# A change to a kernel

A Trainium2 kernel in raw Bass. Each change is traced through the code before it is run; then its result is given, and at the end why.

## The inputs

The reference program's inputs, by name, type and shape:

~~~text
x: float32 [32, 64, 128]
ctx_1024: float32 [32, 1601, 128]
mask_BxS2_bf1: bool [32, 1601]
L0_xattn_self_out_w: float32 [128, 128]
L0_xattn_self_out_b: float32 [128]
L0_xattn_cross_in_w: float32 [384, 128]
L0_xattn_cross_in_b: float32 [384]
L0_xattn_cross_out_w: float32 [128, 128]
L0_xattn_cross_out_b: float32 [128]
L0_xattn_ln1_g: float32 [128]
L0_xattn_ln1_b: float32 [128]
L0_xattn_ln2_g: float32 [128]
L0_xattn_ln2_b: float32 [128]
L0_xattn_ln3_g: float32 [128]
L0_xattn_ln3_b: float32 [128]
L0_xattn_ffn_w1: float32 [512, 128]
L0_xattn_ffn_b1: float32 [512]
L0_xattn_ffn_w2: float32 [128, 512]
L0_xattn_ffn_b2: float32 [128]
L0_attn_Wq: float32 [128, 128]
L0_attn_Wk: float32 [128, 128]
L0_attn_Wv: float32 [128, 128]
L0_attn_Wo: float32 [128, 128]
L0_attn_fmq_w: float32 [16, 16]
L0_attn_fmq_b: float32 [16]
L0_attn_fmk_w: float32 [16, 16]
L0_attn_fmk_b: float32 [16]
L0_attn_rms_w: float32 [16]
L0_ffn_Wr: float32 [128, 8]
L0_ffn_br: float32 [8]
L0_ffn_W1: float32 [8, 128, 192]
L0_ffn_b1: float32 [8, 192]
L0_ffn_W2: float32 [8, 192, 128]
L0_ffn_b2: float32 [8, 128]
L1_xattn_Wq: float32 [1024, 128]
L1_xattn_Wkv: float32 [2048, 128]
L1_xattn_Wout: float32 [128, 1024]
L1_xattn_b_out: float32 [128]
L1_attn_wq: float32 [128, 128]
L1_attn_bq: float32 [128]
L1_attn_wk: float32 [128, 128]
L1_attn_bk: float32 [128]
L1_attn_wv: float32 [128, 128]
L1_attn_bv: float32 [128]
L1_attn_wg: float32 [128, 128]
L1_attn_bg: float32 [128]
L1_attn_wo: float32 [128, 128]
L1_attn_bo: float32 [128]
L1_attn_wd: float32 [16, 128]
L1_attn_bd: float32 [16]
L1_attn_gamma: float32 [128]
L1_attn_beta: float32 [128]
L1_ffn_Wr: float32 [128, 8]
L1_ffn_br: float32 [8]
L1_ffn_W1: float32 [8, 128, 512]
L1_ffn_b1: float32 [8, 512]
L1_ffn_W2: float32 [8, 128, 512]
L1_ffn_b2: float32 [8, 512]
L1_ffn_W3: float32 [8, 512, 128]
L1_ffn_b3: float32 [8, 128]
~~~

## The kernel

This version passes the check below. Parts that the changes do not touch are left out, as marked.

~~~python
from contextlib import ExitStack
import numpy as np
import concourse.bass as bass
from concourse import mybir
P = 128
B, L, D = 32, 64, 128
S = 1601
PAIRS = B // 2
G = 4
GROUPS = PAIRS // G
H = 16
HD = D // H
HP = H // 2
LH = 8
LD = D // LH
XD = 64
HR = 32
HV = HD + 1
STEPS = 7
E = 8
F0 = 512
F1 = 192
F2 = 512
U1 = E * F1 // P
FT = F2 // P
TOPU = 5
PAD = 8 - TOPU
EPS = 1e-5
BIG = 3.0e38
GONE = -1.0e30
# ... lines 31 to 38 left out
AX = mybir.AxisListType.X
STAGES = 9
def layout(items):
    at, n = {}, 0
    for name, w in items:
        at[name] = (n, w)
        n += w
# ... lines 46 to 52 stand in the diff
R_ITEMS = [("self_out_b", D), ("c_out_b", D), ("ln1_g", D), ("ln1_b", D), ("ln2_g", D), ("ln2_b", D),
           ("ln3_g", D), ("ln3_b", D), ("ffn_b2", D), ("rms", D), ("x_b", D), ("a_bv", D), ("a_bg", D),
           ("a_bo", D), ("a_g", D), ("a_b", D), ("br1", E), ("br2", E), ("a_bd", H)]
R_AT, R_N = layout(R_ITEMS)
C_ITEMS = [("ident", P), ("head8", H), ("head16", LH), ("stack", L), ("half", 2), ("avg64", P), ("avg512", P),
# ... lines 58 to 61 left out
def constants():
# ... lines 63 to 72 left out
    row = p % L
# ... lines 74 to 77 left out
    row = p % HR
# ... lines 79 to 105 left out
def build(nc, A, out, stages=STAGES):
    ctx = ExitStack()
    with ctx:
        c = Shared()
        c.nc, c.A, c.out = nc, A, out
        c.sem = lambda name: ctx.enter_context(nc.semaphore(name))
        sb = lambda name, shape, dt=F32: ctx.enter_context(nc.sbuf_tensor(name, shape, dt))
        c.ps = ctx.enter_context(nc.psum_tensor("banks", [P, 8, 512], F32))
        c.w = sb("weights", [P, W_N])
        c.r = sb("rows", [P, R_N])
        c.c = sb("consts", [P, C_N])
        c.x = sb("x", [P, PAIRS, D])
        c.y = sb("y", [P, PAIRS, D])
        c.xT = sb("xT", [P, PAIRS + 1, D])
        c.o = sb("o", [P, PAIRS, D])
        c.fold = sb("fold", [P, H, D])
        c.foldv = sb("foldv", [P, H, D])
        c.one = sb("one", [P, 1])
        c.dec = sb("minus_5_ln2", [P, 1])
# ... lines 125 to 130 stand in the diff
            s, n = W_AT[name]
            return c.w[:, s + a:s + (n if b is None else b)]
        def R(name):
            s, n = R_AT[name]
            return c.r[:, s:s + n]
        def C(name):
            s, n = C_AT[name]
            return c.c[:, s:s + n]
        c.W, c.R, c.C = W, R, C
        c.loaded = ctx.enter_context(nc.semaphore("inputs_loaded"))
        c.stored = ctx.enter_context(nc.semaphore("output_stored"))
# ... lines 142 to 144 left out
        for n, segment in enumerate(segments):
# ... lines 146 to 151 left out
            c.sem = new_sem
# ... lines 153 to 157 left out
def run_segment(c, parts, last):
    nc = c.nc
    before = []
    for m in parts:
        m.before, before = before, m.after
    with nc.Block() as block:
# ... lines 164 to 172 left out
        def _(sp):
# ... lines 174 to 180 left out
        def _(pe):
            run("pe", pe)
        @block.vector
        def _(dve):
            run("dve", dve)
        @block.scalar
        def _(act):
            run("act", act)
        @block.gpsimd
        def _(pool):
# ... lines 191 to 193 left out
        self.c, self.at = c, 0
    def f32(self, *shape):
        n = int(np.prod(shape))
        v = self.c.arena[:, self.at:self.at + n]
        self.at += n
        assert self.at <= self.c.ARENA, self.at
        if len(shape) > 1:
            names = "abcd"[:len(shape)]
            v = v.rearrange(f"p ({' '.join(names)}) -> p {' '.join(names)}", **dict(zip(names[1:], shape[1:])))
        return v
# ... lines 204 to 212 left out
def nth(g, j, per=G):
    return g * per + (j + 1)
def spread(ap, n, axis=2):
    if axis == 2:
        return ap.unsqueeze(2).to_broadcast([P, ap.shape[1], n])
    return ap.unsqueeze(1).to_broadcast([P, n, ap.shape[1]])
def setup(c):
    A = c.A
    m = Stage()
    constant = c.sem("constants_set")
    def sp(eng):
        eng.dma_start(c.w[:], A["weights"]).then_inc(c.loaded, 16)
        eng.dma_start(c.r[:], A["rows"]).then_inc(c.loaded, 16)
        eng.dma_start(c.c[:], A["consts"]).then_inc(c.loaded, 16)
        eng.dma_start(c.x[:], A["x"].rearrange("(i b) l d -> (b l) i d", b=2)).then_inc(c.loaded, 16)
    def pool(eng):
        eng.memset(c.xT[:, PAIRS, :], 0.0).then_inc(constant, 1)
# ... lines 230 to 237 stand in the diff
    dve.memset(c.spare[:, n:n + 1], 0.0)
    c.spared += 1
def wait_if(eng, sem, value):
    if value > 0:
        eng.wait_ge(sem, value)
class Norm:
    def __init__(self, c, k, name, affine=None):
        self.c, self.affine = c, affine
        self.stats = k.f32(G, 6)
        self.mv = k.f32(G, 2)
        self.rstd = k.f32(G, 1)
        self.s_stats, self.s_mv, self.s_rstd = (c.sem(f"{name}_{n}") for n in ("stats", "mean_var", "rstd"))
        self.log = k.f32(G)
        self.s_log = c.sem(f"{name}_log")
        self.ready = c.sem(f"{name}_ready")
        if affine:
            self.s_n, self.s_g = c.sem(f"{name}_normed"), c.sem(f"{name}_scaled")
    def dve(self, eng, g, src, dst, wait=None):
        for j in range(G):
            if wait:
                wait(j)
            eng.bn_stats(self.stats[:, j, :], src(j)).then_inc(self.s_stats, 1)
# ... lines 260 to 263 left out
        last = self.s_n if self.affine else self.ready
# ... lines 265 to 276 left out
    def act(self, eng, g):
        eng.wait_ge(self.s_mv, g * G + G)
        eng.activation(self.log, self.mv[:, :, 1], ACT.Ln, bias=self.c.eps[:, 0:1]).then_inc(self.s_log, 1)
        eng.wait_ge(self.s_log, g + 1)
        eng.activation(self.rstd[:, :, 0], self.log, ACT.Exp, scale=-0.5).then_inc(self.s_rstd, 1)
class Turn:
    def __init__(self, c, name):
        self.c = c
        self.ps, self.ready = c.sem(f"{name}_psum"), c.sem(f"{name}_ready")
    def pe(self, eng, g, src, bank, made):
        for j in range(G):
            eng.wait_ge(made, nth(g, j))
            eng.transpose(bank(j), src(j), self.c.C("ident")).then_inc(self.ps, 1)
    def act(self, eng, g, bank, dst, **kw):
        for j in range(G):
            eng.wait_ge(self.ps, nth(g, j))
            eng.activation(dst(j), bank(j), ACT.Identity if kw else ACT.Copy, **kw).then_inc(self.ready, 1)
# ... lines 294 to 296 left out
        self.spread = k.f32(G, 2, H * L)
# ... lines 298 to 366 left out
def self_attention(c):
    m = Stage()
    k = Carver(c)
    xn, xT = k.f32(G, D), k.f32(G, D)
    sc = k.f32(G, H, L + PAD)
    rest = k.f32(G, H, L + PAD)
    m8 = k.f32(G, H, 8)
    pr = k.f32(G, H * L)
    den, rden = k.f32(G, H), k.f32(G, H)
    on, oT, t = k.f32(G, D), k.f32(G, D), k.f32(G, D)
    pre, ln1 = Norm(c, k, "sa_pre"), Norm(c, k, "sa_ln1", ("ln1_g", "ln1_b"))
    turn, turno, turny = Turn(c, "sa_xT"), Turn(c, "sa_oT"), Turn(c, "sa_yT")
    mix = HeadMix(c, k, "sa")
    s = {n: c.sem(f"sa_{n}") for n in ("sentinels", "scores_copied", "top8", "marked", "shifted", "exps", "probs",
                                       "sums", "recips", "heads", "proj", "added", "biased", "y_kept")}
# ... lines 382 to 409 left out
                eng.tensor_reduce(den[:, j, :], heads(pr[:, j, :]), AX, ALU.add).then_inc(s["sums"], 1)
# ... lines 411 to 426 left out
    def pe(eng):
        for g in range(GROUPS):
            wait_if(eng, turny.ready, g * G)
            turn.pe(eng, g, rows(xn), A_, pre.ready)
            mix.pe_values(eng, g, rows(xT), turn.ready, c.C("ident"))
            mix.pe_scores(eng, g, rows(xT), turn.ready, None)
            mix.pe_turn(eng, g, rows(pr), s["probs"], s["scores_copied"])
            mix.pe_mix(eng, g)
            turno.pe(eng, g, rows(on), B_, s["heads"])
            for j in range(G):
                eng.wait_ge(turno.ready, nth(g, j))
                eng.matmul(A_(j), oT[:, j, :], c.W("self_out"), start=True, stop=True).then_inc(s["proj"], 1)
            turny.pe(eng, g, rows(on), B_, ln1.ready)
# ... lines 440 to 456 left out
    def pool(eng):
        for g in range(GROUPS):
            mix.pool_spread(eng, g, rows(xT), turn.ready)
            for j in range(G):
                eng.wait_ge(s["top8"], nth(g, j))
                eng.tensor_tensor(heads(pr[:, j, :]), sc[:, j, :, 0:L],
                                  m8[:, j, :, PAD:PAD + 1].to_broadcast([P, H, L]),
                                  ALU.subtract).then_inc(s["shifted"], 1)
            for j in range(G):
                eng.wait_ge(ln1.ready, nth(g, j))
                eng.tensor_copy(c.y[:, g * G + j, :], on[:, j, :]).then_inc(s["y_kept"], 1)
    m.engines = dict(pe=pe, dve=dve, act=act, pool=pool)
    m.after = [(turny.ready, PAIRS), (s["y_kept"], PAIRS)]
# ... lines 470 to 475 left out
    ctxT = k.f32(2, S)
# ... lines 477 to 480 left out
    pr = k.f32(4, 1024)
# ... lines 482 to 488 left out
    sem = lambda n: c.sem(f"x0_{n}")
# ... lines 490 to 769 left out
        eng.tensor_copy(unit, c.C("ident")).then_inc(unit_made, 1)
# ... lines 771 to 845 left out
    m.engines = dict(sp=sp, pool=pool, pe=pe, dve=dve, act=act)
    m.after = [(f_out, PAIRS * UNITS)]
    return m
def rows(buf):
    return lambda j: buf[:, j, :]
def feed_forward(c):
# ... lines 852 to 854 left out
    x2T, hT = k.f32(G * P), k.f32(F0 // P, G * P)
    ln2, ln3 = Norm(c, k, "ff_ln2", ("ln2_g", "ln2_b")), Norm(c, k, "ff_ln3", ("ln3_g", "ln3_b"))
    turn = Turn(c, "ff_xT")
# ... lines 858 to 878 left out
    def act(eng):
        for g in range(GROUPS):
            wait_if(eng, s["x_ready"], g * G)
            for j in range(G):
                eng.activation(oT[:, j, :], c.o[:, g * G + j, :], ACT.Identity,
                               bias=c.W("c_bv")).then_inc(s["o_copied"], 1)
            ln2.act(eng, g)
            turn.act(eng, g, B_, lambda j: x2T[:, j * P:(j + 1) * P])
            for f in range(F0 // P):
                eng.wait_ge(s["hidden_psum"], g * (F0 // P) + f + 1)
                eng.activation(hT[:, f, :], c.ps[:, f, :], ACT.Gelu, bias=c.W("ffn_b1", f, f + 1)).then_inc(s["hidden"], 1)
            ln3.act(eng, g)
# ... lines 891 to 909 left out
                eng.tensor_tensor(x, x, t[:, j, :], ALU.add).then_inc(s["x_ready"], 1)
    m.engines = dict(pe=pe, dve=dve, act=act)
    m.after = [(s["x_ready"], PAIRS)]
    return m
def linear_attention(c):
# ... lines 915 to 917 left out
    xn, xT = k.f32(G, D), k.f32(G, D)
    qf, kf, v = k.f32(G, 2, P), k.f32(G, 2, P), k.f32(G, D)
    qs = k.f32(G, 2, 2, LH * L)
    at = k.f32(G, LH * L)
    sq, on, oT = k.f32(G, D), k.f32(G, D), k.f32(G, D)
    ss, lg, rr = k.f32(G, LH), k.f32(G, LH), k.f32(G, LH)
    pre, turn, turno = Norm(c, k, "la_pre"), Turn(c, "la_xT"), Turn(c, "la_oT")
# ... lines 925 to 961 left out
    def act(eng):
# ... lines 963 to 968 left out
        for g in range(GROUPS):
            pre.act(eng, g)
            turn.act(eng, g, A_, rows(xT))
            for j in range(G):
                eng.wait_ge(s["proj"], nth(g, j))
                for dst, at_, b in ((qf, 0, "l_bq"), (kf, P, "l_bk")):
                    src = c.ps[:, 2 * j + 1, at_:at_ + P]
                    eng.activation(dst[:, j, 0, :], src, ACT.Exp, bias=c.W(b)).then_inc(s["features"], 1)
                    eng.activation(dst[:, j, 1, :], src, ACT.Exp, scale=-1.0,
                                   bias=nb[:, 0:1] if b == "l_bq" else nb[:, 1:2]).then_inc(s["features"], 1)
# ... lines 979 to 987 left out
    def pool(eng):
        for g in range(GROUPS):
            for j in range(G):
                for f in range(2):
                    eng.wait_ge(s["features"], g * 5 * G + 5 * j + 1 + f)
                    for b in range(2):
                        eng.tensor_tensor(qs[:, j, f, b, :].rearrange("p (h q) -> p h q", h=LH),
                                          spread(qf[:, j, f, b * L:(b + 1) * L], LH, 1), spread(c.C("head16"), L),
                                          ALU.mult).then_inc(s["spread"], 1)
    def dve(eng):
        for g in range(GROUPS):
            pre.dve(eng, g, lambda j: c.x[:, g * G + j, :], rows(xn))
            for j in range(G):
                eng.wait_ge(s["attn_psum"], nth(g, j))
                eng.tensor_tensor(at[:, j, :].rearrange("p (h q) -> p h q", h=LH),
                                  c.ps[:, 2 * j, :].rearrange("p (h q) -> p h q", h=LH),
                                  spread(c.C("causal"), LH, 1), ALU.mult).then_inc(s["attn"], 1)
            for j in range(G):
                eng.wait_ge(s["squares"], nth(g, j))
                eng.tensor_reduce(ss[:, j, :], heads(sq[:, j, :], LH), AX, ALU.add).then_inc(s["sums"], 1)
            eng.wait_ge(s["rstd"], g + 1)
            for j in range(G):
                eng.tensor_tensor(heads(on[:, j, :], LH), heads(B_(j), LH), spread(rr[:, j, :], LD),
                                  ALU.mult).then_inc(s["scaled"], 1)
            for j in range(G):
                eng.wait_ge(s["scaled"], nth(g, j))
                eng.tensor_tensor(on[:, j, :], on[:, j, :], c.R("rms"), ALU.mult).then_inc(s["heads"], 1)
            for j in range(G):
                eng.wait_ge(s["out_psum"], nth(g, j))
                x = c.x[:, g * G + j, :]
                eng.tensor_tensor(x, B_(j), x, ALU.add).then_inc(s["x_ready"], 1)
    m.engines = dict(pe=pe, dve=dve, act=act, pool=pool)
    m.after = [(s["x_ready"], PAIRS)]
    return m
def mixture(c, layer):
# ... lines 1023 to 1226 stand in the diff
def queries_1(c):
    m = Stage()
    k = Carver(c)
    w = k.f32(4, HP * D)
    xn = k.f32(G, D)
    pre, turn = Norm(c, k, "q1_pre"), Turn(c, "q1_xT")
    s = {n: c.sem(f"q1_{n}") for n in ("w_loaded", "fold_psum", "folded")}
    def sp(eng):
        eng.dma_start(w.rearrange("p a n -> p (a n)"), c.A["xw"]).then_inc(s["w_loaded"], 16)
    def pe(eng):
        eng.wait_ge(s["w_loaded"], 16)
        for a in range(2):
            if a == 1:
                eng.wait_ge(s["folded"], 4)
            for q in range(4):
                for h2 in range(2):
                    r = slice(h2 * XD, (h2 + 1) * XD)
                    for x in range(2):
                        hp = 2 * q + x
                        mm = eng.matmul(c.ps[:, 2 * q + h2, x * D:(x + 1) * D], w[r, 2 * a, hp * D:(hp + 1) * D],
                                        w[r, 2 * a + 1, hp * D:(hp + 1) * D], start=True, stop=True)
                mm.then_inc(s["fold_psum"], 1)
        eng.wait_ge(s["folded"], 8)
        for g in range(GROUPS):
            turn.pe(eng, g, rows(xn), lambda j: c.ps[:, 2 * j, 0:P], pre.ready)
    def act(eng):
        for a, dst in ((0, c.fold), (1, c.foldv)):
            for q in range(4):
                eng.wait_ge(s["fold_psum"], 4 * a + q + 1)
                eng.activation(dst[:, 4 * q:4 * q + 4, :].rearrange("p (x h) d -> p h x d", h=2),
                               c.ps[:, 2 * q:2 * q + 2, 0:2 * D].rearrange("p h (x d) -> p h x d", x=2),
                               ACT.Copy).then_inc(s["folded"], 1)
        for g in range(GROUPS):
            pre.act(eng, g)
            turn.act(eng, g, lambda j: c.ps[:, 2 * j, 0:P], lambda j: c.xT[:, g * G + j, :])
    def dve(eng):
        for g in range(GROUPS):
            pre.dve(eng, g, lambda j: c.x[:, g * G + j, :], rows(xn), wait=lambda j: wait_if(eng, turn.ready, g * G))
    m.engines = dict(sp=sp, pe=pe, dve=dve, act=act)
    m.after = [(turn.ready, PAIRS), (s["folded"], 8)]
    return m
def cross_attention_1(c):
    m = Stage()
    scale = XD ** -0.5
    T = HP
    TILES = B * T
    k = Carver(c)
    ctxT = k.f32(2, S)
# ... lines 1275 to 1277 left out
    sm = k.f32(4, S)
# ... lines 1279 to 1286 left out
    acc = k.f32(2, D)
    first_acc = k.f32(D)
    sem = lambda n: c.sem(f"x1_{n}")
    two = lambda n: [sem(f"{n}{i}") for i in range(2)]
    ctxT_loaded, mask_loaded, ctx_loaded = two("ctxT_loaded"), two("mask_loaded"), two("ctx_loaded")
    ctx_high, ctx_split, hidden = sem("ctx_high"), sem("ctx_split"), sem("mask_ready")
    q_ps, q_made, q_high, q_split = sem("q_psum"), sem("q_made"), sem("q_high"), sem("q_split")
    scored, taken = [sem("scores_a"), sem("scores_b")], [sem("scores_taken_a"), sem("scores_taken_b")]
    shift, exps = sem("shift_ready"), sem("probs_ready")
    t_ps, t_act, t_dve = sem("turned_psum"), sem("turned_by_act"), sem("turned_by_dve")
    mixed, u_made = sem("mixed_pair"), sem("mix_copied")
    bias_ready, y_ps, recips, y_added = sem("bias_ready"), sem("y_psum"), sem("recips"), sem("y_added")
    f_ps, out_made = sem("out_psum"), sem("out_made")
    chunks = [(0, 512), (512, 1024), (1024, 1536), (1536, S)]
    halves = [(0, 1024), (1024, S)]
# ... lines 1302 to 1304 left out
    def sp(eng):
# ... lines 1306 to 1316 left out
    def pool(eng):
        one = lambda n: c.one[:].to_broadcast([P, n])
        for bt in range(B):
            b = bt % 2
            eng.wait_ge(ctxT_loaded[b], bt // 2 * 16 + 16)
            wait_if(eng, scored[1], (bt - 1) * T)
            eng.tensor_tensor(ch[:, b, 0:S], ctxT[:, b, :], one(S), ALU.mult).then_inc(ctx_high, 1)
            eng.wait_ge(ctx_high, bt + 1)
            eng.tensor_tensor(cl[:, b, 0:S], ctxT[:, b, :], ch[:, b, 0:S], ALU.subtract).then_inc(ctx_split, 1)
            eng.wait_ge(mask_loaded[b], bt // 2 * 16 + 16)
            wait_if(eng, taken[1], (bt - 1) * T)
            eng.tensor_scalar(hide[:, b, :], mrow8[:, b, 0:S], -1.0, -GONE, ALU.add, ALU.mult).then_inc(hidden, 1)
            eng.wait_ge(q_made, bt * 2 + 2)
            eng.tensor_tensor(qh[:, b, :], qf, one(H * L), ALU.mult).then_inc(q_high, 1)
            eng.wait_ge(q_high, bt + 1)
            eng.tensor_tensor(ql[:, b, :], qf, qh[:, b, :], ALU.subtract).then_inc(q_split, 1)
    def pe(eng):
# ... lines 1334 to 1338 left out
        def scores(g, half):
            b, hp = g // T % 2, g % T
# ... lines 1341 to 1352 left out
        def turn(g, gr):
# ... lines 1354 to 1427 left out
        at = g % 2 * P
# ... lines 1429 to 1519 left out
    m.engines = dict(sp=sp, pool=pool, pe=pe, dve=dve, act=act)
    m.after = [(out_made, B)]
    return m
def rotary_attention(c):
# ... lines 1524 to 1526 left out
    xn, xT = k.f32(G, D), k.f32(G, D)
# ... lines 1528 to 1532 left out
    rs, ms = k.f32(G, H), k.f32(G, H)
    pre, turn, turno = Norm(c, k, "ra_pre"), Turn(c, "ra_xT"), Turn(c, "ra_oT")
# ... lines 1535 to 1585 left out
    def act(eng):
# ... lines 1587 to 1590 left out
        for g in range(GROUPS):
# ... lines 1592 to 1598 left out
            steps(eng, ["decay_p"], g, lambda j: eng.activation(dk[:, j, :], dk[:, j, :], ACT.Exp, scale=-8.0 * LN2,
                                                                bias=c.dec[:, 0:1]).then_inc(s["decay_x"], 1))
            steps(eng, ["decay_x"], g, lambda j: eng.activation(dk[:, j, :], dk[:, j, :], ACT.Ln, scale=-1.0,
                                                                bias=c.one[:, 0:1]).then_inc(s["decay"], 1))
            steps(eng, ["shifted"], g, lambda j: eng.activation(sc[:, j, :], sc[:, j, :], ACT.Exp).then_inc(s["exps"], 1))
# ... lines 1604 to 1611 left out
    def pool(eng):
        for g in range(GROUPS):
            mix.pool_spread(eng, g, rows(kT), s["qk"])
            def dist(j):
                for x in range(2):
                    eng.tensor_tensor(heads(dd[:, j, x * 512:(x + 1) * 512], LH), spread(c.C("dist"), LH, 1),
                                      spread(dk[:, j, x * LH:(x + 1) * LH], L), ALU.mult).then_inc(s["dist"], 1)
            steps(eng, ["decay"], g, dist)
    def dve(eng):
        for g in range(GROUPS):
            wait_if(eng, turno.ready, g * G)
            pre.dve(eng, g, lambda j: c.x[:, g * G + j, :], rows(xn))
            def biased(j):
# ... lines 1625 to 1665 left out
            steps(eng, ["exps"], g, lambda j: eng.tensor_reduce(den[:, j, :], heads(sc[:, j, :]), AX,
                                                                ALU.add).then_inc(s["sums"], 1))
            steps(eng, ["sums"], g, lambda j: eng.reciprocal(rden[:, j, :], den[:, j, :]).then_inc(s["recips"], 1))
# ... lines 1669 to 1672 left out
            steps(eng, ["recips"], g, attn)
            steps(eng, ["heads"], g, lambda j: eng.tensor_tensor(on[:, j, :], on[:, j, :], c.R("a_bv"),
                                                                 ALU.add).then_inc(s["attn"], 1))
            steps(eng, ["attn"], g, lambda j: eng.tensor_reduce(rs[:, j, :], heads(on[:, j, :]), AX,
                                                                ALU.add).then_inc(s["rowsum"], 1))
            steps(eng, ["mu_psum"], g, lambda j: eng.tensor_tensor(heads(on[:, j, :]), heads(on[:, j, :]),
                  spread(c.ps[:, 2 * j + 1, 0:H], HD), ALU.subtract).then_inc(s["centred"], 1))
            steps(eng, ["centred"], g, lambda j: eng.tensor_tensor(gz[:, j, :], on[:, j, :], on[:, j, :],
                                                                   ALU.mult).then_inc(s["sqs"], 1))
            steps(eng, ["sqs"], g, lambda j: eng.tensor_reduce(ms[:, j, :], heads(gz[:, j, :]), AX,
                                                               ALU.add).then_inc(s["sqsum"], 1))
            steps(eng, ["rstd"], g, lambda j: eng.tensor_tensor(heads(on[:, j, :]), heads(on[:, j, :]),
                  spread(rs[:, j, :], HD), ALU.mult).then_inc(s["normed"], 1))
            steps(eng, ["normed"], g, lambda j: eng.tensor_tensor(on[:, j, :], on[:, j, :], c.R("a_g"),
                                                                  ALU.mult).then_inc(s["g1"], 1))
            steps(eng, ["g1"], g, lambda j: eng.tensor_tensor(on[:, j, :], on[:, j, :], c.R("a_b"),
                                                              ALU.add).then_inc(s["g2"], 1))
            steps(eng, ["g2"], g, lambda j: eng.tensor_tensor(on[:, j, :], on[:, j, :], ge[:, j, :],
                                                              ALU.mult).then_inc(s["gated"], 1))
            def out(j):
                x = c.x[:, g * G + j, :]
                eng.tensor_tensor(x, B_(j), x, ALU.add).then_inc(s["x_ready"], 1)
            steps(eng, ["out_psum"], g, out)
    m.engines = dict(pe=pe, dve=dve, act=act, pool=pool)
    m.after = [(s["x_ready"], PAIRS)]
# ... lines 1698 to 1704 stand in the diff
    from concourse import mybir as _mybir
    from concourse.bass_utils import run_bass_kernel_spmd as _run
    v = {n: _np.asarray(a) for n, a in inputs.items()}
    f = _np.float32
    def rows_of(a, n=P):
        t = a.shape[0] // n
# ... lines 1711 to 1720 stand in the diff
            z[i * LD:(i + 1) * LD, i * LD:(i + 1) * LD] = a
        return z
    ciw, cib = v["L0_xattn_cross_in_w"], v["L0_xattn_cross_in_b"]
    kq = _np.zeros((P,), int)
    wq, bq = _np.zeros((P, 4, P), f), _np.zeros((P, 4), f)
    for rt in range(2):
        for s4 in range(4):
            for r2 in range(2):
                e = (8 * (s4 // 2) + 4 * rt + 2 * (s4 % 2) + r2) * HD
                at = L * rt + HD * r2
                kq[at + 2 * HD * s4:at + 2 * HD * s4 + HD] = e + _np.arange(HD)
                for part in range(3):
                    to = at + 2 * HD * part
                    wq[:, s4, to:to + HD] = ciw[e:e + HD].T
                    bq[to:to + HD, s4] = cib[e:e + HD]
    w = dict(self_out=v["L0_xattn_self_out_w"].T, c_wq=wq, c_wk=ciw[D + kq].T, c_wv=ciw[2 * D:].T,
             c_out=v["L0_xattn_cross_out_w"].T, ffn1=v["L0_xattn_ffn_w1"].T, ffn2=rows_of(v["L0_xattn_ffn_w2"].T),
# ... lines 1738 to 1745 stand in the diff
             l_bq=col(v["L0_attn_fmq_b"]), l_bk=col(v["L0_attn_fmk_b"]),
             a_bq=col(v["L1_attn_bq"]), a_bk=col(v["L1_attn_bk"]))
    r = dict(self_out_b="L0_xattn_self_out_b", c_out_b="L0_xattn_cross_out_b", ln1_g="L0_xattn_ln1_g",
             ln1_b="L0_xattn_ln1_b", ln2_g="L0_xattn_ln2_g", ln2_b="L0_xattn_ln2_b", ln3_g="L0_xattn_ln3_g",
             ln3_b="L0_xattn_ln3_b", ffn_b2="L0_xattn_ffn_b2", rms="L0_attn_rms_w", x_b="L1_xattn_b_out",
             a_bv="L1_attn_bv", a_bg="L1_attn_bg", a_bo="L1_attn_bo", a_g="L1_attn_gamma", a_b="L1_attn_beta",
             br1="L0_ffn_br", br2="L1_ffn_br", a_bd="L1_attn_bd")
    row = lambda a, n: _np.tile(a, n // a.shape[0])
    ctx = v["ctx_1024"]
    a = dict(
        x=v["x"], ctx=ctx, ctxT=_np.ascontiguousarray(ctx.transpose(0, 2, 1)),
        mask=v["mask_BxS2_bf1"].view(_np.uint8),
# ... lines 1758 to 1764 stand in the diff
                                                 v["L1_xattn_Wout"].T)], 1),
    )
    nc = _bacc.Bacc("TRN2", target_bir_lowering=False, num_devices=1)
    arrays, args = {}, {}
    for name in _INS:
        arr = _np.ascontiguousarray(a[name])
        arrays[f"in_{name}"] = arr
        args[name] = nc.dram_tensor(f"in_{name}", arr.shape, _mybir.dt.from_np(arr.dtype), kind="ExternalInput").ap()
# ... lines 1773 to 1776 left out
~~~

## The check

Each version is built for the chip and then run in the instruction-level simulator with its race detector on. The run must end, and the outputs must be finite and agree with the reference within bounds. A version can fail by a data race, a semaphore race, a deadlock, NaN or inf, wrong values, a read of memory that it has not written, or a refusal by the build. The simulator fills memory that was never written with NaN and refuses most reads of bytes that still belong to an earlier tile. The race detector takes semaphore waits and drains, with what follows from them, as order. Queue order serves between TensorE's matmuls and transposes, except in the row-tile case below; on another engine it does not order a compute instruction's write after an earlier compute instruction's read, whatever the distance. It also counts as data races, when nothing orders them, two engines on one PSUM bank and 32-partition quadrant, reads included; two matmuls from different row tiles of one tiling mode into one bank and quadrant; and two Pool instructions in which different Q7 cores both read or both write the same 16 partitions, the cores being counted from each operand's start partition. A wait on an engine's compute instruction covers its earlier compute instructions. Most reads of SBUF or PSUM bytes last written under another tensor's name are refused, padding included.

## Change 1, to the kernel above

~~~diff
--- before.py
+++ after.py
@@ -46,7 +46,7 @@
     return at, n
 W_ITEMS = [("self_out", D), ("c_wq", 4 * P), ("c_wk", P), ("c_wv", D), ("c_out", D), ("ffn1", F0), ("ffn2", F0),
            ("l_wq", D), ("l_wk", D), ("l_wv", D), ("l_wo", D), ("l_fq", D), ("l_fk", D),
-           ("r1", E), ("r2", E), ("m1_b1", U1), ("m1_b2", D), ("m2_b1", E * FT), ("m2_b2", E * FT), ("m2_b3", D),
+           ("r1", E), ("r2", E), ("m1_b1", U1), ("m2_b1", E * FT), ("m2_b2", E * FT),
            ("a_wq", D), ("a_wqT", D), ("a_wk", D), ("a_wkT", D), ("a_wv", D), ("a_wg", D), ("a_wo", D), ("a_wd", H),
            ("c_bq", 4), ("c_bk", 1), ("c_bv", 1), ("ffn_b1", F0 // P), ("l_bq", 1), ("l_bk", 1), ("a_bq", 1), ("a_bk", 1)]
 W_AT, W_N = layout(W_ITEMS)
@@ -125,6 +125,7 @@
         c.spare = sb("spare", [P, 64])
         c.spared = 0
         c.eps = sb("eps", [P, 1])
+        c.power = sb("minus_half", [P, 1])
         c.ARENA = 33000
         c.arena = sb("arena", [P, c.ARENA])
         def W(name, a=0, b=None):
@@ -230,8 +231,9 @@
         eng.memset(c.one[:], 1.0).then_inc(constant, 1)
         eng.memset(c.dec[:], -5.0 * LN2).then_inc(constant, 1)
         eng.memset(c.eps[:], EPS).then_inc(constant, 1)
+        eng.memset(c.power[:], -0.5).then_inc(constant, 1)
     m.engines = dict(sp=sp, pool=pool)
-    m.after = [(c.loaded, 64), (constant, 4)]
+    m.after = [(c.loaded, 64), (constant, 5)]
     return m
 def settle(c, dve):
     n = c.spared % 64
@@ -1023,204 +1025,206 @@
     m = Stage()
     nm = f"m{layer}"
     k = Carver(c)
+    N = PAIRS
     if layer == 1:
-        w1, w2 = k.f32(E * F1), k.f32(U1 * D)
+        w1, w2, w3 = k.f32(E * F1), None, k.f32(2 * E * D)
         units, bias, router, row = U1, "m1_b1", "r1", "br1"
+        need = lambda e: [(3 * e // 2, 2 * e), (3 * e // 2 + 1, 2 * e + 1)]
     else:
         w1, w2, w3 = k.f32(E * F2), k.f32(E * F2), k.f32(E * FT * D)
         units, bias, router, row = E * FT, "m2_b1", "r2", "br2"
-    xn, xT = k.f32(G, D), k.f32(G * P)
-    lg, nm_, ex, sm, rs = k.f32(G, E), k.f32(G, 1), k.f32(G, E), k.f32(G, 1), k.f32(G, 1)
+        need = lambda e: [(e * FT + f, e * FT + f) for f in range(FT)]
+    bo = k.f32(G * D)
+    xn = k.f32(N, D)
+    stats, mv, var, rstd = k.f32(N, 6), k.f32(N, 2), k.f32(N), k.f32(N)
+    lg, ex, sm, rs = k.f32(N, E), k.f32(N, E), k.f32(N), k.f32(N)
     NS = 6
-    pr, rest, m8 = k.f32(G, E + NS), k.f32(G, E + NS), k.f32(G, 8)
-    comb, combT = k.f32(G, E), k.f32(G, P)
+    pr, rest, m8 = k.f32(N, E + NS), k.f32(N, E + NS), k.f32(N, 8)
+    comb, combT = k.f32(N, E), k.f32(P)
     NH = 4
     hT = k.f32(NH, G * P)
     gate = k.f32(2, G * P) if layer == 2 else None
-    acc = k.f32(G, D)
-    pre, turn = Norm(c, k, f"{nm}_pre"), Turn(c, f"{nm}_xT")
-    names = ["w_loaded", "sentinels", "logits", "biased", "max", "exps", "recips", "probs", "top8", "marked", "chosen",
-             "comb", "combT_psum", "combT", "bias_psum", "acc", "out_psum", "x_ready", "gate"]
+    names = ["w_loaded", "sentinels", "stats", "mean_var", "var", "rstd", "normed", "turned_psum", "xT", "logits", "biased",
+             "max", "shifted", "exps", "sums", "recips", "probs", "top8", "marked", "chosen", "comb", "combT_psum", "combT",
+             "bias_psum", "bias_added", "hidden_psum", "gate", "hidden", "out_psum", "out_added"]
     s = {n: c.sem(f"{nm}_{n}") for n in names}
-    hp = [c.sem(f"{nm}_hidden_psum{i}") for i in range(2)]
-    hr = [c.sem(f"{nm}_hidden{i}") for i in range(NH)]
     A = c.A
-    nw = 2 if layer == 1 else 3
-    def parts(e):
-        if layer == 2:
-            return [(e * FT + f, 0, P) for f in range(FT)]
-        a = e * F1
-        return [(a // P, 0, P), (a // P + 1, 0, P // 2)] if a % P == 0 else [(a // P, P // 2, P // 2), (a // P + 1, 0, P)]
+    last_use = {u: e for e in range(E) for u, _ in need(e)}
+    xT = lambda g: c.xT[:, g * G:(g + 1) * G, :].rearrange("p i d -> p (i d)")
     def sp(eng):
-        eng.dma_start(w1, A[f"{nm}w1"]).then_inc(s["w_loaded"], 16)
-        eng.dma_start(w2, A[f"{nm}w2"]).then_inc(s["w_loaded"], 16)
-        if layer == 2:
-            eng.dma_start(w3, A["m2w3"]).then_inc(s["w_loaded"], 16)
-    LG = lambda j: c.ps[:, 1, j * E:(j + 1) * E]
-    CT = lambda j: c.ps[0:E, 2, j * P:(j + 1) * P]
-    BI = lambda j: c.ps[:, 3, j * P:(j + 1) * P]
-    uses = [[u for u in range(units) if u % NH == q] for q in range(NH)]
-    last_use = {}
-    first_use = {}
-    for e in range(E):
-        for u, _, _ in parts(e):
-            last_use[u] = e
-            first_use.setdefault(u, e)
+        for w, name in (((w1, "m1w1"), (w3, "m1w2"), (bo, "m1bo")) if layer == 1 else
+                        ((w1, "m2w1"), (w2, "m2w2"), (w3, "m2w3"), (bo, "m2bo"))):
+            eng.dma_start(w, A[name]).then_inc(s["w_loaded"], 16)
+    nw = 3 if layer == 1 else 4
     def pe(eng):
+        for g in range(GROUPS):
+            for j in range(G):
+                i = g * G + j
+                eng.wait_ge(s["normed"], i + 1)
+                mm = eng.transpose(c.ps[:, g, j * P:(j + 1) * P], xn[:, i, :], c.C("ident"))
+            mm.then_inc(s["turned_psum"], 1)
+        for g in range(GROUPS):
+            eng.wait_ge(s["xT"], g + 1)
+            for j in range(G):
+                i = g * G + j
+                mm = eng.matmul(c.ps[:, 6, i * E:(i + 1) * E], c.xT[:, i, :], c.W(router), start=True, stop=True)
+        mm.then_inc(s["logits"], 1)
         eng.wait_ge(s["w_loaded"], 16 * nw)
-        for g in range(GROUPS):
-            wait_if(eng, s["x_ready"], g * G)
-            turn.pe(eng, g, rows(xn), lambda j: c.ps[:, 4 + j, 0:P], pre.ready)
-            eng.wait_ge(turn.ready, g * G + G)
-            for j in range(G):
-                mm = eng.matmul(LG(j), xT[:, j * P:(j + 1) * P], c.W(router), start=True, stop=True)
-            mm.then_inc(s["logits"], 1)
-            for j in range(G):
-                eng.wait_ge(s["comb"], nth(g, j))
-                mm = eng.transpose(CT(j), comb[:, j, :], c.C("ident"))
-            mm.then_inc(s["combT_psum"], 1)
-            eng.wait_ge(s["combT"], g + 1)
-            for j in range(G):
-                mm = eng.matmul(BI(j), combT[0:E, j, :], c.W("m1_b2" if layer == 1 else "m2_b3")[0:E, :], start=True, stop=True)
-            mm.then_inc(s["bias_psum"], 1)
-            eng.wait_ge(s["acc"], g * (E + 1) * G + G)
-            def hidden(u):
-                w = slice(u * P, (u + 1) * P)
-                if layer == 1:
-                    bk = u % 2
-                    wait_if(eng, hr[(u - 2) % NH], prev_count(g, u, 2))
-                    eng.matmul(c.ps[:, bk, :], w1[:, w], xT, start=True, stop=True).then_inc(hp[bk], 1)
-                else:
-                    bk = 2 * (u % 2)
-                    wait_if(eng, hr[(u - 2) % NH], prev_count(g, u, 2))
-                    eng.matmul(c.ps[:, bk, :], w1[:, w], xT, start=True, stop=True)
-                    eng.matmul(c.ps[:, bk + 1, :], w2[:, w], xT, start=True, stop=True).then_inc(hp[u % 2], 1)
-            def prev_count(g, u, back):
-                v = u - back
-                per = len(uses[v % NH])
-                return g * per + v // NH + 1 if v >= 0 else g * per
-            done = 0
+        def hidden(g, u):
+            n = g * units + u
+            w = slice(u * P, (u + 1) * P)
+            wait_if(eng, s["hidden"], n - 1)
+            if layer == 1:
+                eng.matmul(c.ps[:, n % 2, :], w1[:, w], xT(g), start=True, stop=True).then_inc(s["hidden_psum"], 1)
+            else:
+                bk = 2 * (n % 2)
+                eng.matmul(c.ps[:, bk, :], w1[:, w], xT(g), start=True, stop=True)
+                eng.matmul(c.ps[:, bk + 1, :], w2[:, w], xT(g), start=True, stop=True).then_inc(s["hidden_psum"], 1)
+        def results(g, e):
+            n = g * E + e
+            wait_if(eng, s["out_added"], n - 1)
+            eng.wait_ge(s["hidden"], g * units + need(e)[-1][0] + 1)
+            for j in range(G):
+                for x, (u, wo) in enumerate(need(e)):
+                    mm = eng.matmul(c.ps[:, 4 + e % 2, j * P:(j + 1) * P], hT[:, (g * units + u) % NH, j * P:(j + 1) * P],
+                                    w3[:, wo * D:(wo + 1) * D], start=x == 0, stop=x == len(need(e)) - 1)
+            mm.then_inc(s["out_psum"], 1)
+        def biases(g):
+            if g == 0:
+                eng.wait_ge(s["comb"], 1)
+                eng.transpose(c.ps[:, 7, 0:P], comb.rearrange("p i e -> p (i e)"), c.C("ident")).then_inc(s["combT_psum"], 1)
+                eng.wait_ge(s["combT"], 1)
+            else:
+                eng.wait_ge(s["bias_added"], g)
+            r = slice(g * G * E, (g + 1) * G * E)
+            eng.matmul(c.ps[:, 6, :], combT[r, :], bo[r, :], start=True, stop=True).then_inc(s["bias_psum"], 1)
+        ahead = 0
+        for g in range(GROUPS):
             for e in range(E):
-                need = max(u for u, _, _ in parts(e))
-                while done <= min(need + 1, units - 1):
-                    hidden(done)
-                    done += 1
-                for u, _, _ in parts(e):
-                    eng.wait_ge(hr[u % NH], g * len(uses[u % NH]) + u // NH + 1)
-                if e >= 2:
-                    eng.wait_ge(s["acc"], g * (E + 1) * G + G * (e - 1) + G)
-                ps = parts(e)
-                for j in range(G):
-                    for n, (u, r0, nr) in enumerate(ps):
-                        wo = w2 if layer == 1 else w3
-                        mm = eng.matmul(c.ps[:, 4 + e % 2, j * P:(j + 1) * P], hT[r0:r0 + nr, u % NH, j * P:(j + 1) * P],
-                                        wo[r0:r0 + nr, u * D:(u + 1) * D], start=n == 0, stop=n == len(ps) - 1)
-                mm.then_inc(s["out_psum"], 1)
-    def free_hidden(eng, g, u):
-        v = u - NH
+                while ahead < GROUPS * units and ahead <= g * units + need(e)[-1][0] + 1:
+                    hidden(ahead // units, ahead % units)
+                    ahead += 1
+                results(g, e)
+                if e == 1:
+                    biases(g)
+    def free_hidden(eng, n):
+        v = n - NH
         if v >= 0:
-            eng.wait_ge(s["out_psum"], g * E + last_use[v] + 1)
-        else:
-            wait_if(eng, s["out_psum"], g * E)
+            eng.wait_ge(s["out_psum"], v // units * E + last_use[v % units] + 1)
     def act(eng):
         for g in range(GROUPS):
-            pre.act(eng, g)
-            turn.act(eng, g, lambda j: c.ps[:, 4 + j, 0:P], lambda j: xT[:, j * P:(j + 1) * P])
-            for j in range(G):
-                eng.wait_ge(s["max"], nth(g, j))
-                eng.activation(ex[:, j, :], lg[:, j, :], ACT.Exp, bias=nm_[:, j, :],
-                               accum_out=sm[:, j, :]).then_inc(s["exps"], 1)
-            eng.wait_ge(s["combT_psum"], g + 1)
-            eng.activation(combT[0:E, :, :], c.ps[0:E, 2, :].rearrange("p (j n) -> p j n", j=G), ACT.Copy).then_inc(s["combT"], 1)
-            for u in range(units):
-                per2 = units // 2
-                eng.wait_ge(hp[u % 2], g * per2 + u // 2 + 1)
-                if layer == 1:
-                    free_hidden(eng, g, u)
-                    eng.activation(hT[:, u % NH, :], c.ps[:, u % 2, :], ACT.Gelu,
-                                   bias=c.W(bias, u, u + 1)).then_inc(hr[u % NH], 1)
-                else:
-                    if u >= 2:
-                        eng.wait_ge(hr[(u - 2) % NH], g * len(uses[0]) + (u - 2) // NH + 1)
-                    eng.activation(gate[:, u % 2, :], c.ps[:, 2 * (u % 2), :], ACT.Silu,
-                                   bias=c.W(bias, u, u + 1)).then_inc(s["gate"], 1)
+            eng.wait_ge(s["turned_psum"], g + 1)
+            eng.activation(xT(g), c.ps[:, g, :], ACT.Copy).then_inc(s["xT"], 1)
+        eng.wait_ge(s["shifted"], 1)
+        eng.activation(ex.rearrange("p i e -> p (i e)"), lg.rearrange("p i e -> p (i e)"), ACT.Exp).then_inc(s["exps"], 1)
+        def weights():
+            eng.wait_ge(s["combT_psum"], 1)
+            eng.activation(combT, c.ps[:, 7, 0:P], ACT.Copy).then_inc(s["combT"], 1)
+        for n in range(GROUPS * units):
+            u = n % units
+            if n == need(1)[-1][0] + 2:
+                weights()
+            eng.wait_ge(s["hidden_psum"], n + 1)
+            if layer == 1:
+                free_hidden(eng, n)
+                eng.activation(hT[:, n % NH, :], c.ps[:, n % 2, :], ACT.Gelu, bias=c.W(bias, u, u + 1)).then_inc(s["hidden"], 1)
+            else:
+                wait_if(eng, s["hidden"], n - 1)
+                eng.activation(gate[:, n % 2, :], c.ps[:, 2 * (n % 2), :], ACT.Silu,
+                               bias=c.W(bias, u, u + 1)).then_inc(s["gate"], 1)
+    def pool(eng):
+        eng.wait_ge(s["mean_var"], N)
+        eng.tensor_tensor(var, mv[:, :, 1], c.eps[:].to_broadcast([P, N]), ALU.add).then_inc(s["var"], 1)
+        eng.wait_ge(s["var"], 1)
+        eng.tensor_tensor(rstd, var, c.power[:].to_broadcast([P, N]), ALU.pow).then_inc(s["rstd"], 1)
     def dve(eng):
         eng.memset(pr[:, :, E:E + NS], BIG).then_inc(s["sentinels"], 1)
-        for g in range(GROUPS):
-            pre.dve(eng, g, lambda j: c.x[:, g * G + j, :], rows(xn))
-            eng.wait_ge(s["logits"], g + 1)
-            for j in range(G):
-                eng.tensor_tensor(lg[:, j, :], LG(j), c.R(row), ALU.add).then_inc(s["biased"], 1)
-            for j in range(G):
-                eng.wait_ge(s["biased"], nth(g, j))
-                eng.tensor_reduce(nm_[:, j, :], lg[:, j, :], AX, ALU.max, negate=True).then_inc(s["max"], 1)
-            if layer == 1:
-                for j in range(G):
-                    eng.wait_ge(s["exps"], nth(g, j))
-                    eng.reciprocal(rs[:, j, :], sm[:, j, :]).then_inc(s["recips"], 1)
-                for j in range(G):
-                    eng.wait_ge(s["recips"], nth(g, j))
-                    eng.tensor_scalar(pr[:, j, 0:E], ex[:, j, :], rs[:, j, :], None, ALU.mult).then_inc(s["probs"], 1)
-            else:
-                for j in range(G):
-                    eng.tensor_copy(pr[:, j, 0:E], lg[:, j, :]).then_inc(s["probs"], 1)
-            for j in range(G):
-                eng.wait_ge(s["sentinels"], 1)
-                eng.wait_ge(s["probs"], nth(g, j))
-                settle(c, eng)
-                eng.max(m8[:, j, :], pr[:, j, :]).then_inc(s["top8"], 1)
-            for j in range(G):
-                eng.wait_ge(s["top8"], nth(g, j))
-                settle(c, eng)
-                eng.match_replace(rest[:, j, :], m8[:, j, :], pr[:, j, :], GONE).then_inc(s["marked"], 1)
-            if layer == 1:
-                for j in range(G):
-                    eng.wait_ge(s["marked"], nth(g, j))
-                    eng.scalar_tensor_tensor(out=comb[:, j, :], in0=rest[:, j, 0:E], scalar=GONE / 2, in1=pr[:, j, 0:E],
-                                             op0=ALU.is_le, op1=ALU.mult).then_inc(s["comb"], 1)
-            else:
-                for j in range(G):
-                    eng.wait_ge(s["marked"], nth(g, j))
-                    eng.wait_ge(s["exps"], nth(g, j))
-                    eng.scalar_tensor_tensor(out=ex[:, j, :], in0=rest[:, j, 0:E], scalar=GONE / 2, in1=ex[:, j, :],
-                                             op0=ALU.is_le, op1=ALU.mult).then_inc(s["chosen"], 1)
-                for j in range(G):
-                    eng.wait_ge(s["chosen"], nth(g, j))
-                    eng.tensor_reduce(rs[:, j, :], ex[:, j, :], AX, ALU.add).then_inc(s["recips"], 1)
-                for j in range(G):
-                    eng.wait_ge(s["recips"], g * 2 * G + j + 1)
-                    eng.reciprocal(sm[:, j, :], rs[:, j, :]).then_inc(s["recips"], 1)
-                for j in range(G):
-                    eng.wait_ge(s["recips"], g * 2 * G + G + j + 1)
-                    eng.tensor_scalar(comb[:, j, :], ex[:, j, :], sm[:, j, :], None, ALU.mult).then_inc(s["comb"], 1)
-            eng.wait_ge(s["bias_psum"], g + 1)
-            for j in range(G):
-                eng.tensor_tensor(acc[:, j, :], BI(j), c.x[:, g * G + j, :], ALU.add).then_inc(s["acc"], 1)
-            def results(e):
-                eng.wait_ge(s["out_psum"], g * E + e + 1)
-                for j in range(G):
-                    eng.wait_ge(s["acc"], g * (E + 1) * G + e * G + j + 1)
-                    eng.scalar_tensor_tensor(out=acc[:, j, :], in0=c.ps[:, 4 + e % 2, j * P:(j + 1) * P],
-                                             scalar=comb[:, j, e:e + 1], in1=acc[:, j, :], op0=ALU.mult,
-                                             op1=ALU.add).then_inc(s["acc"], 1)
-            if layer == 2:
-                for u in range(units):
-                    if u % FT == 2 and u // FT >= 1:
-                        results(u // FT - 1)
-                    eng.wait_ge(s["gate"], g * units + u + 1)
-                    free_hidden(eng, g, u)
-                    eng.scalar_tensor_tensor(out=hT[:, u % NH, :], in0=c.ps[:, 2 * (u % 2) + 1, :],
-                                             scalar=c.W("m2_b2", u, u + 1), in1=gate[:, u % 2, :], op0=ALU.add,
-                                             op1=ALU.mult).then_inc(hr[u % NH], 1)
-                results(E - 1)
-            else:
-                for e in range(E):
-                    results(e)
-            for j in range(G):
-                eng.wait_ge(s["acc"], g * (E + 1) * G + E * G + j + 1)
-                eng.tensor_scalar(c.x[:, g * G + j, :], acc[:, j, :], 1.0, None, ALU.mult).then_inc(s["x_ready"], 1)
-    m.engines = dict(sp=sp, pe=pe, dve=dve, act=act)
-    m.after = [(s["x_ready"], PAIRS)]
+        for i in range(N):
+            eng.bn_stats(stats[:, i, :], c.x[:, i, :]).then_inc(s["stats"], 1)
+        for i in range(N):
+            eng.wait_ge(s["stats"], i + 1)
+            settle(c, eng)
+            eng.bn_aggr(mv[:, i, :], stats[:, i, :]).then_inc(s["mean_var"], 1)
+        eng.wait_ge(s["rstd"], 1)
+        for i in range(N):
+            eng.tensor_scalar(xn[:, i, :], c.x[:, i, :], mv[:, i, 0:1], rstd[:, i:i + 1], ALU.subtract,
+                              ALU.mult).then_inc(s["normed"], 1)
+        eng.wait_ge(s["logits"], 1)
+        eng.tensor_tensor(lg, c.ps[:, 6, 0:N * E].rearrange("p (i e) -> p i e", e=E),
+                          c.R(row).unsqueeze(1).to_broadcast([P, N, E]), ALU.add).then_inc(s["biased"], 1)
+        eng.wait_ge(s["biased"], 1)
+        if layer == 2:
+            eng.tensor_copy(pr[:, :, 0:E], lg).then_inc(s["probs"], 1)
+        eng.tensor_reduce(sm, lg, AX, ALU.max).then_inc(s["max"], 1)
+        eng.wait_ge(s["max"], 1)
+        eng.tensor_tensor(lg, lg, spread(sm, E), ALU.subtract).then_inc(s["shifted"], 1)
+        eng.wait_ge(s["exps"], 1)
+        if layer == 1:
+            eng.tensor_reduce(rs, ex, AX, ALU.add).then_inc(s["sums"], 1)
+            eng.wait_ge(s["sums"], 1)
+            eng.reciprocal(sm, rs).then_inc(s["recips"], 1)
+            eng.wait_ge(s["recips"], 1)
+            eng.tensor_tensor(pr[:, :, 0:E], ex, spread(sm, E), ALU.mult).then_inc(s["probs"], 1)
+        eng.wait_ge(s["sentinels"], 1)
+        eng.wait_ge(s["probs"], 1)
+        settle(c, eng)
+        for i in range(N):
+            last = eng.max(m8[:, i, :], pr[:, i, :])
+        last.then_inc(s["top8"], 1)
+        eng.wait_ge(s["top8"], 1)
+        settle(c, eng)
+        for i in range(N):
+            last = eng.match_replace(rest[:, i, :], m8[:, i, :], pr[:, i, :], GONE)
+        last.then_inc(s["marked"], 1)
+        eng.wait_ge(s["marked"], 1)
+        if layer == 1:
+            eng.scalar_tensor_tensor(out=comb, in0=rest[:, :, 0:E], scalar=GONE / 2, in1=pr[:, :, 0:E], op0=ALU.is_le,
+                                     op1=ALU.mult).then_inc(s["comb"], 1)
+        else:
+            eng.scalar_tensor_tensor(out=ex, in0=rest[:, :, 0:E], scalar=GONE / 2, in1=ex, op0=ALU.is_le,
+                                     op1=ALU.mult).then_inc(s["chosen"], 1)
+            eng.wait_ge(s["chosen"], 1)
+            eng.tensor_reduce(rs, ex, AX, ALU.add).then_inc(s["sums"], 1)
+            eng.wait_ge(s["sums"], 1)
+            eng.reciprocal(sm, rs).then_inc(s["recips"], 1)
+            eng.wait_ge(s["recips"], 1)
+            eng.tensor_tensor(comb, ex, spread(sm, E), ALU.mult).then_inc(s["comb"], 1)
+        eng.wait_ge(s["comb"], 1)
+        def results(g, e):
+            n = g * E + e
+            eng.wait_ge(s["out_psum"], n + 1)
+            wait_if(eng, s["out_added"], n)
+            if e == 2:
+                eng.wait_ge(s["bias_added"], g + 1)
+            for j in range(G):
+                i = g * G + j
+                x = c.x[:, i, :]
+                last = eng.scalar_tensor_tensor(out=x, in0=c.ps[:, 4 + e % 2, j * P:(j + 1) * P], scalar=comb[:, i, e:e + 1],
+                                                in1=x, op0=ALU.mult, op1=ALU.add)
+            last.then_inc(s["out_added"], 1)
+            if e == 1:
+                eng.wait_ge(s["bias_psum"], g + 1)
+                eng.wait_ge(s["out_added"], n + 1)
+                x = c.x[:, g * G:(g + 1) * G, :].rearrange("p i d -> p (i d)")
+                eng.tensor_tensor(x, c.ps[:, 6, :], x, ALU.add).then_inc(s["bias_added"], 1)
+        for g in range(GROUPS):
+            for e in range(E):
+                if layer == 2:
+                    for f in range(FT):
+                        n = g * units + e * FT + f
+                        if f == 2 and n > 2:
+                            results((n - FT) // units, e - 1 if e else E - 1)
+                        eng.wait_ge(s["gate"], n + 1)
+                        free_hidden(eng, n)
+                        eng.scalar_tensor_tensor(out=hT[:, n % NH, :], in0=c.ps[:, 2 * (n % 2) + 1, :],
+                                                 scalar=c.W("m2_b2", n % units, n % units + 1), in1=gate[:, n % 2, :],
+                                                 op0=ALU.add, op1=ALU.mult).then_inc(s["hidden"], 1)
+                else:
+                    results(g, e)
+        if layer == 2:
+            results(GROUPS - 1, E - 1)
+    m.engines = dict(sp=sp, pe=pe, dve=dve, act=act, pool=pool)
+    m.after = [(s["out_added"], GROUPS * E), (s["bias_added"], GROUPS)]
     return m
 def mixture_0(c):
     return mixture(c, 1)
@@ -1698,7 +1702,7 @@
     return m
 def mixture_1(c):
     return mixture(c, 2)
-_INS = ["x", "ctxT", "ctx", "mask", "weights", "rows", "consts", "m1w1", "m1w2", "m2w1", "m2w2", "m2w3", "xw"]
+_INS = ["x", "ctxT", "ctx", "mask", "weights", "rows", "consts", "m1w1", "m1w2", "m1bo", "m2w1", "m2w2", "m2w3", "m2bo", "xw"]
 def kernel(**inputs):
     import numpy as _np
     import concourse.bacc as _bacc
@@ -1711,10 +1715,17 @@
         return a.reshape(t, n, -1).transpose(1, 0, 2).reshape(n, -1)
     def col(a):
         return a.reshape(-1, 1) if a.shape[0] == P else _np.tile(a, P // a.shape[0]).reshape(-1, 1)
-    def top(a):
-        z = _np.zeros((P, a.shape[1]), f)
-        z[:a.shape[0]] = a
-        return z
+    def per_item(a):
+        z = _np.zeros((GROUPS, G, E, G, D), f)
+        for j in range(G):
+            z[:, j, :, j, :] = a
+        return z.reshape(P, G * D)
+    def halves(a):
+        z = _np.zeros((E, 2 * P, D), f)
+        for e in range(E):
+            at = e * F1 % P
+            z[e, at:at + F1] = a[e]
+        return rows_of(z.reshape(E * 2 * P, D))
     def blocks(a):
         z = _np.zeros((P, P), f)
         for i in range(LH):
@@ -1738,8 +1749,8 @@
              l_wq=v["L0_attn_Wq"], l_wk=v["L0_attn_Wk"], l_wv=v["L0_attn_Wv"].T, l_wo=v["L0_attn_Wo"].T,
              l_fq=blocks(v["L0_attn_fmq_w"].T), l_fk=blocks(v["L0_attn_fmk_w"].T),
              r1=v["L0_ffn_Wr"], r2=v["L1_ffn_Wr"], m1_b1=rows_of(v["L0_ffn_b1"].reshape(-1, 1)),
-             m1_b2=top(v["L0_ffn_b2"]), m2_b1=rows_of(v["L1_ffn_b1"].reshape(-1, 1)),
-             m2_b2=rows_of(v["L1_ffn_b2"].reshape(-1, 1)), m2_b3=top(v["L1_ffn_b3"]),
+             m2_b1=rows_of(v["L1_ffn_b1"].reshape(-1, 1)),
+             m2_b2=rows_of(v["L1_ffn_b2"].reshape(-1, 1)),
              a_wq=v["L1_attn_wq"], a_wqT=v["L1_attn_wq"].T, a_wk=v["L1_attn_wk"], a_wkT=v["L1_attn_wk"].T,
              a_wv=v["L1_attn_wv"].T, a_wg=v["L1_attn_wg"].T, a_wo=v["L1_attn_wo"].T, a_wd=v["L1_attn_wd"].T,
              c_bq=bq, c_bk=col(cib[D + kq]), c_bv=col(cib[2 * D:]), ffn_b1=rows_of(v["L0_xattn_ffn_b1"].reshape(-1, 1)),
@@ -1758,7 +1769,8 @@
         weights=_np.concatenate([w[n].reshape(P, width) for n, width in W_ITEMS], 1),
         rows=_np.broadcast_to(_np.concatenate([row(v[r[n]], width) for n, width in R_ITEMS])[None], (P, R_N)),
         consts=constants(),
-        m1w1=v["L0_ffn_W1"].transpose(1, 0, 2).reshape(P, E * F1), m1w2=rows_of(v["L0_ffn_W2"].reshape(E * F1, D)),
+        m1w1=v["L0_ffn_W1"].transpose(1, 0, 2).reshape(P, E * F1), m1w2=halves(v["L0_ffn_W2"]),
+        m1bo=per_item(v["L0_ffn_b2"]), m2bo=per_item(v["L1_ffn_b3"]),
         m2w1=v["L1_ffn_W1"].transpose(1, 0, 2).reshape(P, E * F2), m2w2=v["L1_ffn_W2"].transpose(1, 0, 2).reshape(P, E * F2),
         m2w3=rows_of(v["L1_ffn_W3"].reshape(E * F2, D)),
         xw=_np.concatenate([rows_of(t) for t in (v["L1_xattn_Wq"], v["L1_xattn_Wkv"][:H * XD], v["L1_xattn_Wkv"][H * XD:],
~~~

### Trace

1. Hunks in order.
- `W_ITEMS` loses `m1_b2` and `m2_b3`.
- `c.power` ([P,1]) is added and set by a Pool memset; `constant` goes from 4 to 5.
- `mixture` is rewritten:
  - N=16 items are normalised and routed at once, with rstd by `ALU.pow` on Pool.
  - `c.xT` holds the transposes.
  - `w3` is zero-padded for layer 1, and `bo` is a bias table.
  - Banks 0-3 hold turned/hidden, 4-5 results, 6 logits and biases, 7 the comb transpose.
  - Semaphores are renamed; `out_added` and `bias_added` become the `after`.
- `_INS` gains `m1bo` and `m2bo`.
- The host gains `per_item` and `halves`, and `top` goes.

2. Is `constant` right? Printed Pool increments are xT, one, dec, eps and power, which makes 5 and equals `(constant, 5)`. Both removed names also leave the host dict `w`, and no printed reader of them remains.

3. Space for layer 2 in floats: 3*4096=12288, bo 512, xn 2048, stats/mv/var/rstd 160, lg/ex 256, sm/rs 32, pr/rest 448, m8 128, comb/combT 256, hT 2048, gate 1024. That is about 19200 against 33000. `weights` shrinks by 256 columns while `power` adds one.

4. Host layouts. `per_item` fills `z[:, j, :, j, :]`, shape (4,8,128), so row g*32+j*8+e holds b[e] in columns j*128 onward. The transposed `comb` has row i*8+e with i=4g+j, the same row, and `combT[r,:]` with `bo[r,:]` sums the right products.
`halves` places expert e at offset e*192%128, which is 0 or 64. For e=1, units 1 and 2 pair with w3 blocks 2 and 3, and rows 64.. of unit 1 meet a[1][0:64]. For e=0, unit 1's rows 64-127 meet zeros and finite Gelu values, so they add 0. For e=7, units 10 and 11 pair with blocks 14 and 15. 16 blocks of 128 fill 2048 columns.

5. Normalisation. DVE raises `stats` 16 times, and each `bn_aggr` waits `i + 1`. Pool waits `mean_var` 16, writes `var`, waits `var` 1, then writes `rstd`. DVE waits `rstd` 1, which carries mean_var with it, and makes xn. Operands are SBUF from partition 0 in both Pool instructions, so each core stays on its own 16 partitions. var+eps is positive, hence pow(-0.5) is finite. Is pow legal for a Pool tensor_tensor? The Trainium skill does not say; no printed line rejects it, which leaves a residual risk.

6. Turn and logits. PE waits `normed` up to 16 and transposes into banks 0..3, then ACT copies bank g. PE waits `xT` 1..4 before the logit matmuls, so the later `hidden(0,0)` in bank 0 finds all four reads done. The logits use columns 0..127 of bank 6 as separate finished groups; a start flag clears bits and not data.

7. Router hazards. Layer 2 copies lg into pr, then reduces, then overwrites lg. Is the copy's read ordered before that overwrite? `wait_ge(s["max"], 1)` is on a later DVE instruction, and such a wait covers the earlier copy. Layer 1 rewrites `sm` in the reciprocal: its reader, the shift, precedes `exps`, and DVE waited for that. In layer 2 `ex` is rewritten in place after `exps`, with `chosen`, `sums` and `recips` waited in turn. `max` waits both the sentinels and `probs`. Sixteen max calls write disjoint m8 rows, and `top8` on the last covers all before match_replace. Six BIG sentinels plus two leaders fill the eight, so selection stays top two.

8. Layer 1 pipeline, first trips. At e=0 PE issues hidden 0,1,2; `hidden(2)` waits hidden>=1. results(0,0) waits hidden>=2. At e=1 hidden 3 waits >=2, and results waits >=3. Then `biases(0)` waits `combT`. Can ACT reach `weights()`? Its trigger is n=2+2=4, and n=0..3 need only hidden_psum 1..4, all issued, with no `free_hidden` (v<0). No cycle forms.
Middle, e=4: need units 6,7, ahead to 8. ACT n=7 frees v=3, whose last use is e=2, already issued. At e=7, hidden(12) waits >=11 and ACT n=11 frees v=7, last used at e=5. That is satisfied too.

9. Layer 2, same question. At e=1 PE issues up to hidden 8, which waits hidden>=7. DVE's n=6 first calls results(0,0), whose out_psum 1 was issued before. ACT's gate 8 waits hidden>=7. The trigger is 7+2=9, so ACT serves combT after gate 8, when PE is waiting. DVE n=10 calls results(0,1), needs out_psum 2 and bias_psum 1, and PE issues both before hidden 9. PE's hidden(12) waits >=11, following DVE n=10. At n=34 the call is results(0,7), since 30//32=0. The final results(3,7) closes the 32 increments.

10. Buffer reuse. Hidden banks: PE's wait n-1 means unit n-2 is consumed; in layer 2 DVE raises it after `gate` n-1, so both readers are done. ACT's gate slot has the same wait. hT slot n%4 waits for the last result using v=n-4. Result bank 4+e%2: PE waits out_added>=n-1, so n-2 is consumed, and E is even, keeping parity across groups.
Bank 6: does `biases(0)` collide with DVE's logit read? It waits `comb`, later than that read. `biases(g)` for g>0 waits `bias_added` g, which also separates the different 32-row tiles at partitions 0, 32, 64, 96 writing that bank. The Trainium skill's TensorE page allows those starts. In layer 2 ACT reads bank 2(n%2) and DVE the next bank.

11. Accumulating in `c.x`. Does the first write follow the xn reads of x? DVE waited `logits`, and PE reached it only after normed 16. results n waits out_added n; the bias add waits n+1; e==2 waits bias_added g+1. So x is never updated twice unordered, and it sums x, weighted results and bias.

12. End of stage: out_added 32 implies every out_psum, hidden and gate; bias_added 4 implies combT. `w_loaded` needs 48 or 64, matching the 3 or 4 DMAs. How other engines take `before` is in left-out lines. The larger semaphore list (30) is below the old 32 per mixture.

13. Weighing: no fault was reached. The riskiest new access is bank 6, shared by logits and four biases from different row tiles, closed by `eng.wait_ge(s["comb"], 1)` and `eng.wait_ge(s["bias_added"], g)`. What stays open is Pool pow being accepted. A pass is forecast.

Verdict before the run: it passes the check (chance of passing: 83 in 100).

### Result

The version passed the check. It also gave the right result on a Trainium2 chip.

## Why change 1 passed

A near version failed with a data race:

~~~text
RaceCondition: Single-core race (core 0)
READ(x) without proper synchronization with prior op WRITE(x) which is DVE instruction #2840, but this READ is only synchronized with DVE instructions through #2839.
Prior Instruction I-23036 : DVE TensorTensor wait:S[m1_out_added]>=2 out=[dt.float32@x_set:[[2048, 128], [1, 512]]] in=[dt.float32@banks_set+3072:[[4096, 128], [1, 512]], dt.float32@x_set:[[2048, 128], [1, 512]]] op=AluOpType.add  update:S[m1_bias_added]++1
[cut]
~~~

From that version to this one:

~~~diff
--- before.py
+++ after.py
@@ -1195,4 +1195,6 @@
             eng.wait_ge(s["out_psum"], n + 1)
             wait_if(eng, s["out_added"], n)
+            if e == 2:
+                eng.wait_ge(s["bias_added"], g + 1)
             for j in range(G):
                 i = g * G + j
~~~

The easiest place to break is the read-modify-write chain on `c.x`. In each group DVE updates the same x slices by `results(g, 0)`, `results(g, 1)`, the bias add, then `results(g, 2)`. The rule, which the message states and the Trainium skill's Vector engine page supports, is that DVE queue order does not make a read after an earlier DVE write safe; a wait or an explicit drain must cover the write.

For most links `wait_if(eng, s["out_added"], n)` does this. The bias add, however, increments `bias_added`, not `out_added`, and it is issued after the instruction that raises `out_added` to n. So at e == 2 the wait on `out_added` covers DVE only up to the instruction just before the bias add. `if e == 2: eng.wait_ge(s["bias_added"], g + 1)` covers the bias add itself.

The near version lacks exactly these two lines. Its message names the prior write as the TensorTensor add on x that waits `S[m1_out_added]>=2` and updates `m1_bias_added`, that is, the bias add of group 0, instruction #2840, while the read is synchronised only through #2839. The reading instruction is not printed; it is likely the first scalar_tensor_tensor of `results(0, 2)`, whose `in1=x` reads those bytes.

The trace in hindsight. Step 11 decided it: it follows the waits on `c.x` and names `bias_added` g+1 at e==2, the line the near version lacks. Step 13, though, ranks bank 6 as the riskiest access; the near run shows the x chain was one wait from failing.

Step 7's "six BIG sentinels plus two leaders fill the eight" recounts correctly as 6+2=8. Step 3's sum recounts to 19200. Step 9's "DVE n=10 calls results(0,1)" holds, since 10 = 2*4+2.

The pass settles the doubt of step 5 over Pool `ALU.pow`: it built, and the chip gave the right result. Step 12 rested on left-out lines for `before`.

To carry over. When a DVE in-place accumulation gains a step that increments a different semaphore from the rest of the chain, check that the next instruction touching those bytes waits on that semaphore, or that another wait or a drain covers that step, because the chain's own count stops one instruction short.
